# A change to a kernel

A Trainium2 kernel in raw Bass. Each change is traced through the code before it is run; then its result is given, and at the end why.

## The inputs

From the reference program:

~~~python
kernel_name = 'mk_xattn_ffn_d1_seqx_r2_1772a6'
~~~

The reference program's inputs, by name, type and shape:

~~~text
x: float32 [4, 2048, 512]
ctx_1024: float32 [4, 154, 512]
L0_xattn_Wq: float32 [1024, 512]
L0_xattn_Wk: float32 [512, 512]
L0_xattn_Wv: float32 [256, 512]
L0_xattn_Wo: float32 [512, 512]
L0_xattn_lam: float32 []
L0_xattn_g: float32 [512]
L0_ffn_ln1_g: float32 [512]
L0_ffn_ln1_b: float32 [512]
L0_ffn_w1: float32 [2048, 512]
L0_ffn_b1: float32 [2048]
L0_ffn_ln2_g: float32 [2048]
L0_ffn_ln2_b: float32 [2048]
L0_ffn_w2: float32 [512, 2048]
L0_ffn_b2: float32 [512]
~~~

## The kernel

This version passes the check below. Parts that the changes do not touch are left out, as marked.

~~~python
import math
from contextlib import ExitStack
import concourse.bass as bass
from concourse import mybir
F32 = mybir.dt.float32
F16 = mybir.dt.float16
ALU = mybir.AluOpType
ACT = mybir.ActivationFunctionType
AX = mybir.AxisListType
P = 128
D = 512
KD = D // P
BATCH, T, S = 4, 2048, 154
H, KV, DH = 16, 8, 32
HID = 2048
JH = HID // P
TB = 512
TT = TB // P
NBLK = BATCH * T // TB
BLK_PER_BATCH = T // TB
UNITS = 2 * H
KUNITS = 2 * KV
QM = UNITS * DH // P
UPT = P // DH
SR = S - P
SPAD = P + DH
STK = 3 * DH
STKM = STK + 3
MSCALE = 64.0
WSCALE = 256.0
LOG_PSCALE = math.log(1024.0)
VSCALE = 16.0
VC = DH + 1
EPS = 1e-5
LAMBDA_INIT = 0.8 - 0.6 * math.exp(-0.3 * 12)
UPB = 3
TBLK = -(-UNITS // UPB)
# ... lines 38 to 44 stand in the diff
LN1_ROWS_AT = {2: (0,), 3: (1,), 4: (2,), 5: (3,)}
X_HI_AT = {6: (0,), 7: (1,), 8: (2,), 9: (3,)}
X_LO_AT = {7: (0,), 8: (1,), 9: (2,), 10: (3,)}
def tokens(text):
    return [(w[0], int(w[1:])) for w in text.split()]
PE_PROLOGUE = tokens("x0 q0 q1 q2 a0 q3 m0 q4 m1 q5 t0 t1 m2 q6 t2 m3 q7 t3 m4 t4 t5 m5 t6 t7 m6 t8 t9 m7 t10 t11 m8 t12 t13 "
                     "m9 t14 t15 m10 n0")
DVE_PROLOGUE = tokens("x0 a0 t0 t1 t2 t3 m0 t4 t5 m1 t6 t7 m2 t8 m3 t9 t10 m4 t11 m5 t12 t13 m6 t14 t15 m7 m8 m9 m10 n0 n1")
ACT_PROLOGUE = tokens("x0 q0 q1 a0 q2 s0 q3 q4 q5 t0 t1 q6 t2 q7 t3 t4 t5 t6 t7 t8 t9 t10 t11 t12 t13 t14 t15")
POOL_PROLOGUE = tokens("q0 q1 p0 q2 q3 p1 q4 q5 p2 q6 q7 p3")
FIRST = tokens("r1 w0 s0 b0 w1 s1 x1 w2 v0 w3 s2 q0 w4 v1 w5 s3 w6 v2 w7 s4 q1 t0 w8 v3 w9 s5 q2 w10 v4 s6 t1 w11 v5 s7 q3 w12 v6 t2 "
               "w13 v7 w14 w15")
# ... lines 57 to 68 left out
def key_unit(slot):
    u = UPT * ORDER[slot // UPT] + slot % UPT
    return u // H * KV + (u % H) // (H // KV)
# ... lines 72 to 74 left out
def wait(eng, sem, c, per, k):
    if isinstance(c, int) and c * per + k <= 0:
        return
    eng.wait_ge(sem, c * per + k)
# ... lines 79 to 83 left out
def build(nc, x, ctx, wq, wk, wv, wo, lam, g, ln1_g, ln1_b, w1, b1, ln2_g, ln2_b, w2, b2, out):
    x_blk = x.rearrange("b t d -> (b t) d").rearrange("(c s p) d -> c p s d", s=TT, p=P)
    out_blk = out.rearrange("b t d -> (b t) d").rearrange("(c s p) d -> c p s d", s=TT, p=P)
    k_store = nc.dram_tensor("k_store", (STKM, KUNITS, BATCH, SPAD), F16, kind="Internal").ap()
    v_store = nc.dram_tensor("v_store", (BATCH, P, 2 * (KV * DH + QM // 2 * P)), F16, kind="Internal").ap()
    VM = KV * DH
    with ExitStack() as es:
        def sb(name, shape, dt):
            return es.enter_context(nc.sbuf_tensor(name, shape, dt))
        def sem(name):
            return es.enter_context(nc.semaphore(name))
        ps = es.enter_context(nc.psum_tensor("ps", [P, 8, 512], F32))
        B_SREST, B_Q, B_O, B_L = 4, 5, 6, 7
        def row_bank(c, tb):
            return (B_O, B_L, 0, 1)[tb % row_banks(c)]
# ... lines 99 to 105 stand in the diff
            if c == 1 and n == 0:
                return B_Q
            return (B_L, B_Q, B_Q, B_Q, B_L, 0, 1, 0)[n]
        B_H = 4
        wqT_hi, wqT_lo = sb("wqT_hi", [P, KD, 2 * H * DH], F16), sb("wqT_lo", [P, KD, 2 * H * DH], F16)
        woT_hi, woT_lo = sb("woT_hi", [P, KD, D], F16), sb("woT_lo", [P, KD, D], F16)
# ... lines 112 to 128 left out
        k_att = sb("k_att", [P, KUNITS, SPAD], F16)
        MR = QM // 2 * UPT
        v_att = sb("v_att", [P, KV * (VC + DH) + MR * (VC + DH)], F16)
        v_main = v_att[:, 0:KV * VC].rearrange("p (h c) -> p h c", c=VC)
        v_main_lo = v_att[:, KV * VC:KV * (VC + DH)].rearrange("p (h c) -> p h c", c=DH)
        v_rest = v_att[:, KV * (VC + DH):KV * (VC + DH) + MR * VC].rearrange("p (m i c) -> p m i c", i=UPT, c=VC)
        v_rest_lo = v_att[:, KV * (VC + DH) + MR * VC:].rearrange("p (m i c) -> p m i c", i=UPT, c=DH)
        stack_raw = sb("stack_raw", [P, UNITS * TB // 2], F32)
        stack = stack_raw[:].bitcast(F16).rearrange("p (u t) -> p u t", u=UNITS)
# ... lines 138 to 152 left out
        probs = probs_raw.rearrange("p (b n t) -> p b n t", b=2, n=5)
# ... lines 154 to 178 left out
        p_split = [p16[:], attn_raw[:, 3 * TB:8 * TB].bitcast(F16).rearrange("p (e n t) -> p e n t", e=2, n=5)]
# ... lines 180 to 194 left out
        k16 = attn_raw[:, 0:KV * BATCH * SPAD // 2].bitcast(F16).rearrange(
# ... lines 196 to 200 left out
        krows, kshift = k_att[0:2], k_att[0:3]
# ... lines 202 to 213 left out
        s_ident0, s_ident, s_consts = sem("ident_zero"), sem("ident_ready"), sem("consts_ready")
        s_vec, s_vect, s_vecc = sem("vectors_loaded"), sem("vectors_transposed"), sem("vectors_copied")
        s_w = [sem(f"ffn_weights_loaded{n}") for n in range(W_PIECES)]
        s_stage = [sem(f"stage_loaded{n}") for n in range(NSTG)]
        s_tile, s_tile_hi, s_tile_out = sem("tile_transposed"), sem("tile_hi"), sem("tile_out")
        s_gcol = sem("g_scaled")
        s_kv, s_k_hi, s_k_lo = sem("kv_product"), sem("k_hi"), sem("k_lo")
        s_kst, s_vst = sem("k_stored"), [sem(f"v_stored{b}") for b in range(BATCH)]
        s_krst, s_vhi, s_vnew = sem("key_rows_stored"), sem("v_scaled_and_hi"), sem("v_new")
        s_vones, s_sones, s_sone_row = sem("v_ones"), sem("stack_ones"), sem("stack_ones_stored")
        s_krows, s_v0 = sem("key_rows"), sem("v_cleared")
        s_aabs = sem("abs_summed_by_scalar")
        s_abs, s_abssum, s_scale = sem("abs_summed"), sem("abs_total"), sem("scale_step")
        s_round, s_sign, s_ternT, s_ternC = (sem(n) for n in (
            "weights_rounded", "sign_ready", "ternary_transposed", "ternary_copied"))
        s_w2 = sem("w2_transposed")
        s_b1ln, s_l2, s_pick, s_lnrow, s_lncopy, s_spread, s_bias, s_rows = (sem(n) for n in (
            "b1ln_split", "ln2_split", "pick_ready", "ln2_product", "ln2_copied", "ln2_spread", "bias_ready", "rows_ready"))
        s_xin, s_xres, s_katt, s_vatt = (sem(n) for n in (
            "x_in_loaded", "x_res_loaded", "k_att_loaded", "v_att_loaded"))
        s_st1, s_ag1, s_var1, s_rstd1, s_xhat1 = (sem(n) for n in (
            "ln1_stats", "ln1_aggr", "ln1_var", "ln1_rstd", "ln1_rows"))
        s_off1 = sem("ln1_offsets")
        s_xt, s_xt_hi, s_xt_lo = sem("x_transposed"), sem("x_hi"), sem("x_lo")
        s_xr_hi, s_xr32, s_xr_lo, s_xd = sem("x_rows_hi"), sem("x_rows_f32"), sem("x_rows_lo"), sem("x_rows_transposed")
        s_q, s_q_hi, s_q_lo = sem("q_product"), sem("q_hi"), sem("q_lo")
        s_pair_seen = sem("q_pair_seen")
        s_qst = [sem("even_pair_stacked"), sem("odd_pair_stacked")]
# ... lines 242 to 249 stand in the diff
        s_ast, s_aag, s_amq = sem("attn_stats"), sem("attn_aggr"), sem("attn_mean_square")
        s_var2, s_rstd2, s_rsc = sem("rms_var"), sem("rms_rstd"), sem("rms_scaled")
        s_wo, s_mid, s_st2, s_ag2, s_var3, s_rstd3, s_xhat2 = (sem(n) for n in (
            "out_projected", "mid_ready", "ln2_stats", "ln2_aggr", "ln2_var", "ln2_rstd", "ln2_rows"))
        s_ht, s_ht_hi, s_ht_lo = sem("h_transposed"), sem("h_hi"), sem("h_lo")
        s_f1, s_gelu, s_gsq, s_gg_hi, s_gg_lo, s_acc = (sem(n) for n in (
            "hidden", "gelu", "gelu_square", "gelu_hi", "gelu_lo", "gelu_summed"))
        s_f2, s_sums, s_gln, s_rstd4, s_const = (sem(n) for n in (
            "ffn_out", "gelu_sums", "gelu_ln_step", "gelu_rstd", "const_added"))
        s_stored = [sem(f"out_stored{tt}") for tt in range(TT)]
        s_gstep, s_gscaled = sem("gelu_ln_small_step"), sem("gelu_ln_scaled")
# ... lines 261 to 266 left out
        KGRP = [(m, pair) for m in range(KUNITS * DH // P) for pair in range(BATCH // 2)]
# ... lines 268 to 271 left out
        def x_bank(c, tt):
            return (B_Q, B_O, B_L, B_Q)[tt] if c else tt
# ... lines 274 to 285 left out
        def rest_values(b, i):
            rows = slice(DH * i, DH * i + SR)
            part = ps[rows, 6 + b % 2, VM:2 * VM].rearrange("p (m e d) -> p m e d", e=2, d=DH)[:, :, i // 2, :]
            hi, lo = (v_new[b][rows, VM:].bitcast(F16).rearrange(
                "p (h m e d) -> p h m e d", h=2, e=UPT, d=DH)[:, h, :, i, :] for h in range(2))
# ... lines 291 to 328 left out
        def _(sp):
            def setup():
                for n, (src, rows, _, _) in enumerate(tiles):
# ... lines 332 to 351 left out
            def load_keys(b):
                if b:
                    wait(sp, s_s, b * BLK_PER_BATCH, 2 * QM, 0)
                sp.dma_start(k_att[0:STKM], k_store[:, :, b, :]).then_inc(s_katt, 16)
            def load_values(b):
                if b:
                    wait(sp, s_pv, b * BLK_PER_BATCH, QM, 0)
                hi, lo, rest_hi, rest_lo = (v_store[b][:, n0:n1] for n0, n1 in (
                    (0, VM), (VM, 2 * VM), (2 * VM, 2 * VM + MR * DH), (2 * VM + MR * DH, 2 * VM + 2 * MR * DH)))
                sp.dma_start(v_main[:, :, 0:DH], hi.rearrange("p (h d) -> p h d", d=DH)).then_inc(s_vatt, 16)
                sp.dma_start(v_main_lo, lo.rearrange("p (h d) -> p h d", d=DH)).then_inc(s_vatt, 16)
                sp.dma_start(v_rest.rearrange("p m i c -> p (m i) c")[:, :, 0:DH],
                             rest_hi.rearrange("p (h d) -> p h d", d=DH)).then_inc(s_vatt, 16)
                sp.dma_start(v_rest_lo.rearrange("p m i d -> p (m i d)"), rest_lo).then_inc(s_vatt, 16)
            def load_x_in(c):
                if c <= 2:
                    wait(sp, s_xt, c, TT, 0)
# ... lines 369 to 376 stand in the diff
                sp.dma_start_transpose(ternary_out(n)[0], sign_tile(n)).then_inc(s_w2, 16)
            def load_x_res(c, tt):
                if c:
                    wait(sp, s_stored[tt], c, 16, 0)
                sp.dma_start(x_res[:, tt, :], x_blk[c][:, tt, :]).then_inc(s_xres, 16)
            def stack_queries(c, p, before):
                wait(sp, s_q_lo, c, QM, 2 * p + 2)
                if before is not None:
                    sp.sem_inc(s_pair_seen, 1)
                    wait(sp, s_s, before, 2 * QM, 4 * p + 4)
                for i in range(UPT if c else UPT // 2):
                    slots = stack[:, PAIR * p:PAIR * (p + 1), :].rearrange("p (n i) t -> p n i t", n=2)
                    for c3, e in enumerate((0, 1, 0)):
                        sp.dma_start(slots[DH * c3:DH * c3 + DH, :, i, :],
                                     q_pair[p % 2][DH * i:DH * i + DH, :, e, :]).then_inc(s_qst[p % 2], 16)
# ... lines 392 to 397 left out
            def transpose_attn(c, mp):
                wait(sp, s_att_lo, c, KD, mp + 1)
                if c == 0 and mp == 0:
                    sp.wait_ge(s_xt, 2 * TT)
                sp.dma_start_transpose(attn16[:, mp, :, :].rearrange("p e (a t) -> p (e a) t", a=TT),
                                       attn_nat.rearrange("p e t -> p (e t)")).then_inc(s_attT, 16)
            def stack_maxima(c):
                wait(sp, s_nmc, c, 1, 1)
                for e in range(2):
                    sp.dma_start(stack[STK + e:STK + e + 1, :, :],
                                 negmaxT[UNITS * e:UNITS * (e + 1), :]).then_inc(s_nmst, 16)
            def store(c, tt):
                wait(sp, s_out, c, TT, tt + 1)
                sp.dma_start(out_blk[c][:, tt, :], x_res[:, tt, :]).then_inc(s_stored[tt], 16)
            def iteration(i):
                if i:
                    store(i - 1, 0)
                    for tt in range(1, TT):
                        store(i - 1, tt)
                        load_x_res(i, tt - 1)
                    load_x_res(i, TT - 1)
                if i == 0:
                    for p, (n0, n1) in enumerate(((0, 9), (9, 12))):
                        for n in range(n0, n1):
                            transpose_ternary(JH + n)
                        transpose_attn(0, p)
                        stack_queries(1, p, 0)
                    transpose_ternary(JH + 12)
                elif i + 1 < NBLK:
                    for p in range(QATT // 2):
                        transpose_attn(i, p)
                if i + 1 < NBLK and (i + 1) % BLK_PER_BATCH == 0:
                    load_keys((i + 1) // BLK_PER_BATCH)
                if i + 1 < NBLK:
                    transpose_attn(i, KD - 2)
                if i + 2 < NBLK:
                    load_x_in(i + 2)
                if i == 0:
                    for n in range(13, JH):
                        transpose_ternary(JH + n)
                if i + 1 < NBLK:
                    transpose_attn(i, KD - 1)
                if i + 1 < NBLK and (i + 1) % BLK_PER_BATCH == 0:
                    load_values((i + 1) // BLK_PER_BATCH)
                if i + 1 < NBLK:
                    for p in range(0 if i else QATT // 2, QM // 2):
                        stack_queries(i + 1, p, i)
                    if i + 2 < NBLK:
                        transpose_rows(i + 2)
                    stack_maxima(i + 1)
                else:
                    for mp in range(KD):
                        transpose_attn(i, mp)
            setup()
            for p in range(QM // 2):
                stack_queries(0, p, None)
                if p == 1:
                    sp.wait_ge(s_sones, 1)
                    sp.dma_start(stack[STKM - 1:STKM, :, :], stack_ones).then_inc(s_sone_row, 16)
                if p == 0:
                    load_x_in(1)
            sp.wait_ge(s_sign, JH - 2)
            for tt in range(TT):
                load_x_res(0, tt)
            stack_maxima(0)
            for i in range(NBLK):
                iteration(i)
            for tt in range(TT):
                store(NBLK - 1, tt)
            for tt in range(TT):
                sp.wait_ge(s_stored[tt], NBLK * 16)
        @block.gpsimd
        def _(pool):
            def store_keys(m):
                pool.wait_ge(s_k_lo, 2 * m + 2)
                for c3, e in enumerate((0, 0, 1)):
                    dst = k_store[DH * c3:DH * c3 + DH, UPT * m:UPT * m + UPT, :, :]
                    pool.dma_start(dst.rearrange("d u b s -> u d (b s)"), k16[:, m, e, :, :].rearrange(
                        "p b s -> p (b s)")).then_inc(s_kst, 16)
            def setup():
# ... lines 478 to 484 left out
                for b in range(BATCH):
                    pool.dma_start(k_store[STK:STKM, :, b, :], kshift).then_inc(s_krst, 16)
                for m in range(KUNITS // UPT):
                    store_keys(m)
            def stack_queries(p):
                wait(pool, s_q_lo, 0, QM, 2 * p + 2)
                slots = stack[:, PAIR * p:PAIR * (p + 1), :].rearrange("p (n i) t -> p n i t", n=2)
                for i in range(UPT // 2, UPT):
                    for c3, e in enumerate((0, 1, 0)):
                        pool.dma_start(slots[DH * c3:DH * c3 + DH, :, i, :],
                                       q_pair[p % 2][DH * i:DH * i + DH, :, e, :]).then_inc(s_qst0[p % 2], 16)
# ... lines 496 to 501 left out
            def power_half(c, n):
                cols = slice(n * TT // 2, (n + 1) * TT // 2)
                wait(pool, s_var3, c, 2, n + 1)
                pool.tensor_tensor(rstd[:, 2, cols], var[:, 2, cols], neghalf[:, cols], ALU.pow).then_inc(s_rstd3, 1)
            def q_lo(c, n):
                wait(pool, s_q_hi, c, QM, n + 1)
# ... lines 508 to 518 stand in the diff
                    pool.wait_ge(s_rows, 2)
                for tt in tts:
                    pool.tensor_tensor(x_res[:, tt, :], x_res[:, tt, :], out_const[:], ALU.add).then_inc(s_const, 1)
            def sum_gelu(c, j):
                wait(pool, s_gsq, c, JH, j + 1)
                if j == 1:
                    wait(pool, s_sums, c, 1, 0)
                    wait(pool, s_pv, c, QM, QM)
# ... lines 527 to 531 left out
                        ins = pool.tensor_tensor(acc[:, e, :], acc[:, e, :], src[:, j % NG, :], ALU.add)
                ins.then_inc(s_acc, 1)
            def iteration(i):
                ahead, ahead2 = i < NBLK - 1, i < NBLK - 2
                for what, n in ATTEND if i else FIRST:
                    if what == "r":
                        power(0, s_var1, s_rstd1, n)
# ... lines 539 to 546 stand in the diff
                power_half(i, 0)
                if ahead:
                    q_lo(i + 1, QATT)
                power_half(i, 1)
                wait(pool, s_xhat2, i, TT, TT)
                if ahead2:
                    power(0, s_var1, s_rstd1, i + 2)
                if ahead:
                    for n in range(QATT + 1, QM):
# ... lines 556 to 568 left out
            for i in range(NBLK):
                iteration(i)
            add_constant(NBLK - 1, range(TT))
            power(3, s_gln, s_rstd4, NBLK - 1)
        @block.scalar
        def _(act):
            def setup():
                act.wait_ge(s_consts, 1)
                for n, (_, rows, kind, at) in enumerate(tiles):
                    act.wait_ge(s_tile, n + 1)
                    bank = ps[:, n % 4, :].rearrange("p (k r) -> p k r", k=KD)
                    if kind == "ctx":
                        b, r = at
                        act.copy(ctxT[:, :, b, r:r + rows], bank[:, :, 0:rows]).then_inc(s_tile_hi, 1)
                    elif kind in ("wk", "wv"):
                        dst = wkT if kind == "wk" else wvT
                        act.copy(dst[:, :, at * P:(at + 1) * P], bank).then_inc(s_tile_hi, 1)
# ... lines 586 to 593 left out
                    for g in keys_beside(n):
# ... lines 595 to 599 left out
                        act.copy(k16[:, m, 0, 2 * pair:2 * pair + 2, 0:S], src).then_inc(s_k_hi, 1)
# ... lines 601 to 623 left out
            def x_hi(c, tts=range(TT)):
                for tt in tts:
                    wait(act, s_xt, c, TT, tt + 1)
                    act.copy(xrows16[:, 0, :, tt * P:(tt + 1) * P],
                             ps[:, x_bank(c, tt), :].rearrange("p (k t) -> p k t", k=KD)).then_inc(s_xt_hi, 1)
            def q_hi(c, n):
# ... lines 630 to 635 left out
                act.mul(q32[:, n % 2, :], ps[:, query_bank(c, n), :], 1.0 / WSCALE).then_inc(s_q32, 1)
                wait(act, s_q32, c, QM, n + 1)
                act.copy(q_pair[p % 2][:, n % 2, 0, :], q32[:, n % 2, :]).then_inc(s_q_hi, 1)
            def exponentials(c, gi):
                buf, split = gi % 2, p_split[gi % 2]
                wait(act, s_s, c, 2 * QM, 2 * gi + 1)
                if gi == 0 and 0 < c < NBLK - 1:
                    wait_rows(act, s_xt, s_xd, c + 1)
                if gi >= 2:
# ... lines 645 to 655 stand in the diff
                act.copy(attn_nat[:, 0, :], attn.rearrange("p t d -> p (t d)")).then_inc(s_att_hi, 1)
            def h_hi(c):
                wait(act, s_ht, c, 1, 1)
                for k in range(KD):
                    act.activation(rows16[:, 0, k, :], ps[:, B_H + k, :], ACT.Identity,
                                   scale=g1_col[:, k:k + 1]).then_inc(s_ht_hi, 1)
            def gelu(c, j):
# ... lines 663 to 665 left out
                if j >= NG:
                    wait(act, s_acc, c, JH - 1, max(1, j - NG))
                    wait(act, s_gg_lo, c, JH, j - NG + 1)
                act.activation(gelu_t[:, j % NG, :], ps[:, B_H + j % 2, :], ACT.Gelu, bias=bias1[:, j:j + 1],
                               scale=wstep[:, 0:1]).then_inc(s_gelu, 1)
                wait(act, s_gelu, c, JH, j + 1)
# ... lines 672 to 687 left out
            def ternary_copy(n):
# ... lines 689 to 692 left out
                act.copy(dst, src).then_inc(s_ternC, 1)
# ... lines 694 to 698 left out
            def x_rows_hi(c, tts):
                for tt in tts:
                    wait(act, s_xr32, c - 2, TT, tt + 1)
                    act.copy(x_split(tt)[:, 0, :], x_in[:, tt, :]).then_inc(s_xr_hi, 1)
            def load_table(function):
                act.activation(table[:, 1:2], table[:, 0:1], function)
            def iteration(i):
                ahead, ahead2 = i < NBLK - 1, i < NBLK - 2
                for what, n in ATTEND if i else FIRST:
# ... lines 708 to 715 left out
                    elif what == "q" and ahead:
# ... lines 717 to 719 left out
                if ahead:
                    for n in range(QATT, QEARLY):
                        q_hi(i + 1, n)
                h_hi(i)
                if ahead:
# ... lines 725 to 732 left out
                load_table(ACT.Exp)
            setup()
            for what, n in ACT_PROLOGUE:
                if what == "s":
                    for ahead in range(SIGNS_AHEAD):
                        ternary_sign(ahead)
# ... lines 739 to 746 left out
            for i in range(NBLK):
                iteration(i)
        @block.vector
        def _(dve):
# ... lines 751 to 757 left out
            def setup():
# ... lines 759 to 764 left out
                dve.memset(k16.rearrange("p m e b s -> p (m e b) s")[:, :, S:SPAD], 0.0)
# ... lines 766 to 771 left out
                dve.memset(v_main[:, :, DH], 1.0).then_inc(s_vones, 1)
                for i in range(UPT):
                    dve.memset(v_rest[DH * i:DH * i + SR, :, i, DH], 1.0).then_inc(s_vones, 1)
                dve.wait_ge(s_krows, 2)
                dve.memset(kshift[:, :, S:SPAD], 0.0).then_inc(s_krows, 1)
                dve.wait_ge(s_ident, 2)
                dve.tensor_copy(ident16[:], ident[:]).then_inc(s_consts, 1)
                for n, (_, rows, kind, at) in enumerate(tiles):
# ... lines 780 to 782 left out
                    if kind == "wq":
                        dve.wait_ge(s_tile_hi, n + 1)
                        cols = slice(at * P, (at + 1) * P)
                        dve.scalar_tensor_tensor(wqT_lo[:, :, cols], bank, WSCALE, wqT_hi[:, :, cols],
                                                 ALU.mult, ALU.subtract).then_inc(s_tile_out, 1)
                    elif kind == "wo":
                        dve.wait_ge(s_tile_hi, n + 1)
                        cols = slice(at * P, (at + 1) * P)
                        for k in range(KD):
                            ins = dve.scalar_tensor_tensor(woT_lo[:, k, cols], bank[:, k, :], g_col[:, k:k + 1],
                                                           woT_hi[:, k, cols], ALU.mult, ALU.subtract)
                        ins.then_inc(s_tile_out, 1)
                    for g in keys_beside(n):
# ... lines 796 to 798 left out
                        dve.tensor_tensor(k16[:, m, 1, 2 * pair:2 * pair + 2, 0:S], src,
                                          k16[:, m, 0, 2 * pair:2 * pair + 2, 0:S], ALU.subtract).then_inc(s_k_lo, 1)
# ... lines 801 to 804 left out
                    for b in values_beside(n):
# ... lines 806 to 810 left out
                        dve.scalar_tensor_tensor(lo, src, VSCALE, hi, ALU.mult, ALU.subtract).then_inc(s_vnew, 1)
                        for i in range(UPT):
                            src, hi, lo = rest_values(b, i)
                            dve.scalar_tensor_tensor(lo, src, VSCALE, hi, ALU.mult, ALU.subtract).then_inc(s_vnew, 1)
# ... lines 815 to 819 left out
            def weight_scales():
# ... lines 821 to 827 left out
                dve.tensor_tensor(b1ln16[:, :, 1], b1ln_col, b1ln16[:, :, 0], ALU.subtract).then_inc(s_b1ln, 1)
                dve.wait_ge(s_l2, 1)
                for e, col in ((0, g2_col), (1, b2ln_col)):
                    ins = dve.tensor_tensor(ln2_16[:, e, 1, :], col[:], ln2_16[:, e, 0, :], ALU.subtract)
# ... lines 832 to 887 left out
            def ln1_rows(c):
                wait(dve, s_rstd1, c, 1, 1)
                for tt in range(TT):
                    rows = (x_in if c >= 2 else x_in0)[:, tt, :]
                    dve.tensor_scalar(rows, rows, mv[:, 0, tt, 0:1], rstd[:, 0, tt:tt + 1],
                                      ALU.subtract, ALU.mult).then_inc(s_xhat1, 1)
            def x_lo(c, tts=range(TT)):
                for tt in tts:
                    wait(dve, s_xt_hi, c, TT, tt + 1)
                    cols = slice(tt * P, (tt + 1) * P)
                    dve.tensor_tensor(xrows16[:, 1, :, cols], ps[:, x_bank(c, tt), :].rearrange("p (k t) -> p k t", k=KD),
                                      xrows16[:, 0, :, cols], ALU.subtract).then_inc(s_xt_lo, 1)
            def x_rows_lo(c, tts):
                for tt in tts:
                    wait(dve, s_xr_hi, c - 2, TT, tt + 1)
                    dve.tensor_tensor(x_split(tt)[:, 1, :], x_in[:, tt, :], x_split(tt)[:, 0, :],
                                      ALU.subtract).then_inc(s_xr_lo, 1)
# ... lines 905 to 911 left out
            def split_maxima(c):
# ... lines 913 to 916 left out
                wait(dve, s_nmhi, c, 1, 1)
                dve.scalar_tensor_tensor(negmax16[:, :, 1, :], negmax, 1.0 / MSCALE, negmax16[:, :, 0, :],
                                         ALU.mult, ALU.subtract).then_inc(s_nmlo, 1)
            def copy_maxima(c):
                wait(dve, s_nmt, c, 1, 1)
                wait(dve, s_nmst, c, 32, 0)
# ... lines 923 to 934 stand in the diff
                wait(dve, s_pv, c, QM, gi + 1)
                dve.reciprocal(l_inv[:, odd, :, :], sums[:, :, :, DH]).then_inc(s_inv, 1)
                wait(dve, s_inv, c, QM, gi + 1)
                wait(dve, s_att, c, KD, mp)
                if odd:
                    wait(dve, s_att_hi, c, KD, mp)
                dve.tensor_tensor(o_norm[odd].rearrange("p (b u d) -> p b u d", b=2, d=DH), sums[:, :, :, 0:DH],
                                  l_inv[:, odd, :, :].unsqueeze(3).broadcast_to([P, 2, 2 * UPT, DH]),
                                  ALU.mult).then_inc(s_norm, 1)
                if odd:
                    wait(dve, s_norm, c, QM, gi + 1)
                    dve.scalar_tensor_tensor(o_norm[1], o_norm[1], neglam[:, 0:1], o_norm[0],
                                             ALU.mult, ALU.add).then_inc(s_att, 1)
                    wait(dve, s_att, c, KD, mp + 1)
                    for tt in range(TT):
                        ins = dve.bn_stats(attn_stats[:, tt, mp, :], attn[:, tt, :])
                    ins.then_inc(s_ast, 1)
            def attn_lo(c, mp):
                wait(dve, s_att_hi, c, KD, mp + 1)
                dve.tensor_tensor(attn_nat[:, 1, :], attn.rearrange("p t d -> p (t d)"), attn_nat[:, 0, :],
                                  ALU.subtract).then_inc(s_att_lo, 1)
# ... lines 956 to 966 left out
            def mid_rows(c, ahead2):
# ... lines 968 to 976 left out
                def mid(half):
                    for tt in (2 * half, 2 * half + 1):
# ... lines 979 to 981 left out
                def variances(half):
                    tts = slice(2 * half, 2 * half + 2)
                    for tt in (2 * half, 2 * half + 1):
                        wait(dve, s_mid, c, TT, tt + 1)
                        dve.bn_stats(stats[:, 1, tt, :], x_res[:, tt, :]).then_inc(s_st2, 1)
                    wait(dve, s_st2, c, TT, 2 * half + 2)
                    dve.memset(gate[:], 0.0)
                    for tt in (2 * half, 2 * half + 1):
                        ins = dve.bn_aggr(mv[:, 1, tt, :], stats[:, 1, tt, :])
                    ins.then_inc(s_ag2, 1)
                    wait(dve, s_ag2, c, 2, half + 1)
# ... lines 993 to 998 left out
                for tt in range(TT):
                    wait(dve, s_rstd3, c, 2, tt // 2 + 1)
                    dve.tensor_scalar(xhat[:, tt, :], x_res[:, tt, :], mv[:, 1, tt, 0:1], rstd[:, 2, tt:tt + 1],
                                      ALU.subtract, ALU.mult).then_inc(s_xhat2, 1)
            def h_lo(c):
                for k in range(KD):
                    wait(dve, s_ht_hi, c, KD, k + 1)
                    dve.scalar_tensor_tensor(rows16[:, 1, k, :], ps[:, B_H + k, :], g1_col[:, k:k + 1],
                                             rows16[:, 0, k, :], ALU.mult, ALU.subtract).then_inc(s_ht_lo, 1)
            def gelu_lo(c, j):
                wait(dve, s_gg_hi, c, JH, j + 1)
                dve.scalar_tensor_tensor(gg16[:, j, 1, :], gelu_t[:, j % NG, :], g2_col[:, j:j + 1],
                                         gg16[:, j, 0, :], ALU.mult, ALU.subtract).then_inc(s_gg_lo, 1)
            def gelu_norm(c):
# ... lines 1013 to 1018 left out
                dve.scalar_tensor_tensor(var_g[:], ps[:, B_H, TT:2 * TT], 1.0 / HID, meansq_g[:], ALU.mult,
                                         ALU.subtract).then_inc(s_gstep, 1)
                wait(dve, s_gstep, c, G, 3)
                dve.tensor_scalar(var[:, 3, :], var_g[:], EPS, None, ALU.add).then_inc(s_gln, 1)
# ... lines 1023 to 1026 left out
            def add_ffn(c, tt, bank):
# ... lines 1028 to 1031 left out
                dve.scalar_tensor_tensor(x_res[:, tt, :], ps[:, bank, :], scale_g[:, tt:tt + 1], x_res[:, tt, :],
                                         ALU.mult, ALU.add).then_inc(s_y, 1)
            def add_shift(c, tt):
                wait(dve, s_gscaled, c, 1, 1)
                wait(dve, s_y, c, TT, tt + 1)
# ... lines 1037 to 1040 left out
            def iteration(i):
                ahead, ahead2 = i < NBLK - 1, i < NBLK - 2
# ... lines 1043 to 1045 left out
                for what, n in ATTEND if i else FIRST:
                    if what == "s":
                        probs_lo(i, n)
# ... lines 1049 to 1073 left out
                for j in range(JH):
                    beside = maxima_beside(j) if ahead else []
# ... lines 1076 to 1084 left out
                    if ahead and j == TLAST:
                        split_maxima(i + 1)
                if ahead:
# ... lines 1088 to 1103 left out
            for i in range(NBLK):
                iteration(i)
            gelu_norm(NBLK - 1)
            for tt in range(TT):
                add_ffn(NBLK - 1, tt, tt)
                add_shift(NBLK - 1, tt)
        @block.tensor
        def _(pe):
            def setup():
                pe.wait_ge(s_ident, 2)
                for n, (_, rows, kind, at) in enumerate(tiles):
# ... lines 1115 to 1137 left out
                    for b in values_beside(n):
# ... lines 1139 to 1146 left out
                        for k in range(KD):
                            for i in range(UPT):
                                ins = pe.matmul(bank[DH * i:DH * i + SR, VM:2 * VM], ctxT[:, k, b, P:S], wvT[:, k, :],
# ... lines 1150 to 1161 left out
            def ternary(n):
# ... lines 1163 to 1168 left out
                for k in range(KD):
                    cols = slice(k * P, (k + 1) * P)
                    ins = pe.matmul(ps[:, bank, cols], tile[:, cols], ident16[:], start=True, stop=True)
                ins.then_inc(s_ternT, 1)
            def bias_vector():
                pe.wait_ge(s_ternC, JH)
                wait(pe, s_q32, 0, QM, QM)
# ... lines 1176 to 1181 left out
            def output_vectors(j):
                if j == VECTORS_AT[1]:
                    pe.wait_ge(s_l2, 2)
                    wait(pe, s_q32, 1, QM, QM)
# ... lines 1186 to 1204 left out
                    for k in range(KD):
                        ins = pe.transpose(ps[:, x_bank(c, tt), k * P:(k + 1) * P], rows[:, k * P:(k + 1) * P], ident[:])
                    ins.then_inc(s_xt, 1)
            def queries(c, n):
                m = ORDER[n]
                wait_rows(pe, s_xt_lo, s_xd, c)
# ... lines 1211 to 1216 stand in the diff
                    else:
                        wait(pe, s_q32, c, QM, n)
                elif 2 <= n < 4:
                    wait(pe, s_q32, c, QM, n)
                elif n == 4:
                    wait(pe, s_norm, c - 1, QM, QM)
                elif 5 <= n < 7:
                    wait(pe, s_mid, c - 1, TT, n - 4)
                elif n == 7:
                    wait(pe, s_q32, c, QM, 6)
                for k in range(KD):
                    cols = slice(m * P, (m + 1) * P)
                    ins = split_product(ps[:, query_bank(c, n), :], wqT_hi[:, k, cols], wqT_lo[:, k, cols], xrows16[:, 0, k, :],
                                        xrows16[:, 1, k, :], k == 0, k == KD - 1)
                ins.then_inc(s_q, 1)
            def row_scores(c, tb):
# ... lines 1233 to 1241 left out
                elif tb == 2:
                    wait(pe, s_q32, c, QM, QM)
                for w, u in enumerate(range(u0, u1)):
                    ins = pe.matmul(ps[:, row_bank(c, tb), w * S:(w + 1) * S], stack[0:STK, u, tt * P:(tt + 1) * P],
                                    k_att[0:STK, key_unit(u), 0:S], start=True, stop=True)
# ... lines 1247 to 1251 left out
                                       negmax16[:, tt, :, :].rearrange("p e u -> p (e u)"), ident16[:])
                ins.then_inc(s_nmt, 1)
            def scores(c, gi):
                if gi == 0:
                    wait(pe, s_nmst, c, 32, 32)
                    if c == 0:
# ... lines 1258 to 1283 stand in the diff
                    if c == 0:
                        wait(pe, s_xt_lo, 1, TT, TT)
                    elif c < NBLK - 1:
                        wait(pe, s_q32, c + 1, QM, 1)
                for tt in range(TT):
                    cols = slice(tt * P, (tt + 1) * P)
                    o = ps[:, B_O + tt // 2, tt % 2 * UPT * VC:(tt % 2 + 1) * UPT * VC].rearrange("p (i c) -> p i c", c=VC)
                    pe.matmul(o, split[:, 0, 4, cols], v_rest[:, mp, :, :], start=(tt % 2 == 0), stop=False)
                    pe.matmul(o, split[:, 1, 4, cols], v_rest[:, mp, :, :], start=False, stop=False)
                    pe.matmul(o[:, :, 0:DH], split[:, 0, 4, cols], v_rest_lo[:, mp, :, :], start=False, stop=False)
                    for i in range(UPT):
                        kv = (UPT * mp + i) // (H // KV)
                        pe.matmul(o[:, i, :], split[:, 0, i, cols], v_main[:, kv, :], start=False, stop=False)
                        pe.matmul(o[:, i, :], split[:, 1, i, cols], v_main[:, kv, :], start=False, stop=False)
                        ins = pe.matmul(o[:, i, 0:DH], split[:, 0, i, cols], v_main_lo[:, kv, :], start=False,
                                        stop=(tt % 2 == 1 and i == UPT - 1))
                ins.then_inc(s_pv, 1)
            def out_projection(c, tt, pairs):
                wait(pe, s_attT, c, 16 * KD, 16 * (pairs[-1] + 1))
                cols = slice(tt * P, (tt + 1) * P)
# ... lines 1304 to 1308 left out
            def h_transposes(c):
                if c == 0:
                    pe.wait_ge(s_w2, 16 * JH)
                if c < NBLK - 1:
                    wait(pe, s_q32, c + 1, QM, 5)
                else:
                    wait(pe, s_y, c - 1, TT, TT)
# ... lines 1316 to 1320 left out
            def hidden(c, j):
                if j >= 2:
                    wait(pe, s_gelu, c, JH, j - 1)
                for k in range(KD):
                    if j == 0:
                        wait(pe, s_ht_lo, c, KD, k + 1 if k else 2)
                    for e in range(2):
                        ins = pe.matmul(ps[:, B_H + j % 2, :], w1T[:, k, j * P:(j + 1) * P], rows16[:, e, k, :],
                                        start=(k == 0 and e == 0), stop=(k == KD - 1 and e == 1))
                ins.then_inc(s_f1, 1)
# ... lines 1331 to 1339 stand in the diff
                if js[-1] == JH - 1:
                    ins.then_inc(s_f2, 1)
            def ffn_step(c, j, banks):
                wait(pe, s_gg_lo, c, JH, j + 1)
                for tt, bank in enumerate(banks):
                    for e in range(2):
# ... lines 1346 to 1349 left out
            def gelu_sums(c):
                wait(pe, s_acc, c, JH - 1, JH - 1)
                wait(pe, s_gelu, c, JH, JH - 1)
# ... lines 1353 to 1357 left out
            def iteration(i):
                ahead, ahead2 = i < NBLK - 1, i < NBLK - 2
                for what, n in ATTEND if i else FIRST:
                    if what == "s":
                        scores(i, n)
                    elif what == "b":
                        bias_vector()
                    elif what == "x":
                        pe.wait_ge(s_bias, 2)
# ... lines 1367 to 1381 stand in the diff
                        queries(i + 1, n)
                for tt in range(TT):
                    out_projection(i, tt, (0, 1, 2))
                for tt in range(TT):
                    out_projection(i, tt, (3,))
                if ahead:
                    for n in range(QATT, QEARLY):
                        queries(i + 1, n)
                h_transposes(i)
# ... lines 1391 to 1397 stand in the diff
                    if i == 0:
                        output_vectors(j)
                    for tb in beside[:2]:
                        row_scores(i + 1, tb)
                    if j >= FLAG:
                        ffn_step(i, j - FLAG, banks)
                    for tb in beside[2:]:
                        row_scores(i + 1, tb)
                for j in range(JH - FLAG, JH):
                    ffn_step(i, j, banks)
# ... lines 1408 to 1424 left out
            for i in range(NBLK):
                iteration(i)
            gelu_sums(NBLK - 1)
# ... lines 1428 to 1446 left out
~~~

## The check

Each version is built for the chip and then run in the instruction-level simulator with its race detector on. The run must end, and the outputs must be finite and agree with the reference within bounds. A version can fail by a data race, a semaphore race, a deadlock, NaN or inf, wrong values, a read of memory that it has not written, or a refusal by the build. The simulator fills memory that was never written with NaN and refuses most reads of bytes that still belong to an earlier tile.

## Change 1, to the kernel above

~~~diff
--- before.py
+++ after.py
@@ -38,7 +38,10 @@
 NT = TT * TBLK
 ORDER = [m for p in range(QM // 2) for m in (p, p + QM // 2)]
 ATTEND = [(w[0], int(w[1:] or 0)) for w in (
-    "e2 g f2 y0 y1 y2 s0 q0 z0 z1 z2 s1 h3 v0 s2 i3 v1 y3 z3 s3 q1 v2 s4 q2 t0 v3 s5 q3 v4 s6 t1 v5 s7 v6 t2 v7").split()]
+    "e1 c g e2 s0 e3 y0 y1 q0 s1 h1 v0 z0 z1 s2 h2 v1 y2 s3 q1 t0 z2 v2 s4 h3 v3 s5 h4 t1 y3 v4 s6 q2 z3 v5 s7 t2 q3 v6 v7").split()]
+LATE1 = 0
+LATE = {("e", 1): (1, LATE1, 10), ("e", 2): (1, 10, 14), ("e", 3): (1, 14, JH),
+        ("h", 1): (2, 0, 8), ("h", 2): (2, 8, JH), ("h", 3): (3, 0, 8), ("h", 4): (3, 8, JH)}
 QATT, QEARLY = 4, 7
 FLAG = 3
 NG = 3
@@ -99,7 +102,9 @@
         def row_banks(c):
             return 2 if c < 2 else 4
         def ffn_bank(tt):
-            return 2 + tt if tt < 2 else B_Q
+            return (2, 3, B_Q, B_Q)[tt]
+        def upper_banks(c, gi):
+            return slice(2, 5) if gi or c == 0 else slice(5, 8)
         def query_bank(c, n):
             if c == 0:
                 return TT - 1 if n % 2 else B_Q
@@ -242,8 +247,8 @@
         s_qst0 = [sem("even_pair_stacked_by_pool"), sem("odd_pair_stacked_by_pool")]
         s_t, s_tmax, s_nmhi, s_nmlo, s_nmt, s_nmc, s_nmst = (sem(n) for n in (
             "row_scores", "row_max", "negmax_hi", "negmax_lo", "negmax_transposed", "negmax_copied", "negmax_stacked"))
-        s_s, s_p, s_p_hi, s_r_hi, s_lo_dve, s_lo_pool, s_pv, s_inv, s_norm, s_att = (sem(n) for n in (
-            "scores", "probs", "probs_hi", "rest_probs_hi", "probs_lo_by_dve", "probs_lo_by_pool", "values_done", "inverse_sum",
+        s_s, s_p, s_p_hi, s_p_lo, s_pv, s_inv, s_norm, s_att = (sem(n) for n in (
+            "scores", "probs", "probs_hi", "probs_lo", "values_done", "inverse_sum",
             "values_normed", "attn_ready"))
         s_q32, s_y, s_out = sem("q_copied"), sem("ffn_out_read"), sem("out_ready")
         s_attT, s_att_hi, s_att_lo = sem("attn_transposed_by_dma"), sem("attn_hi"), sem("attn_lo")
@@ -369,8 +374,7 @@
                 else:
                     wait(sp, s_xr_lo, c - 2, TT, 0)
                 if c >= 2:
-                    wait(sp, s_lo_dve, c - 2, QM, QM - 1)
-                    wait(sp, s_lo_pool, c - 2, QM, QM - 1)
+                    wait(sp, s_p_lo, c - 2, QM, QM - 1)
                 sp.dma_start(x_in if c >= 2 else x_in0, x_blk[c]).then_inc(s_xin, 16)
             def transpose_ternary(n):
                 sp.wait_ge(s_sign, n + 1)
@@ -508,11 +512,6 @@
                 pair = q_pair[n // 2 % 2]
                 pool.tensor_tensor(pair[:, n % 2, 1, :], q32[:, n % 2, :], pair[:, n % 2, 0, :],
                                    ALU.subtract).then_inc(s_q_lo, 1)
-            def probs_lo(c, gi):
-                wait(pool, s_p_hi, c, 2 * QM, 2 * gi + 1)
-                split = p_split[gi % 2]
-                pool.tensor_tensor(split[:, 1, 0:2, :], probs[:, gi % 2, 0:2, :], split[:, 0, 0:2, :],
-                                   ALU.subtract).then_inc(s_lo_pool, 1)
             def add_constant(c, tts):
                 wait(pool, s_xhat2, c, TT, TT)
                 if c == 0:
@@ -539,8 +538,6 @@
                     elif what == "g" and i:
                         add_constant(i - 1, range(TT))
                         power(3, s_gln, s_rstd4, i - 1)
-                    elif what == "s":
-                        probs_lo(i, n)
                     elif what == "q" and ahead:
                         q_lo(i + 1, n)
                 power(1, s_var2, s_rstd2, i)
@@ -645,11 +642,10 @@
                     wait(act, s_pv, c, QM, gi - 1)
                 act.activation(probs[:, buf, 0:2, :], ps[:, 0:2, :], ACT.Exp).then_inc(s_p, 1)
                 wait(act, s_s, c, 2 * QM, 2 * gi + 2)
-                act.activation(probs[:, buf, 2:5, :], ps[:, 2:5, :], ACT.Exp).then_inc(s_p, 1)
-                for half in range(2):
+                act.activation(probs[:, buf, 2:5, :], ps[:, upper_banks(c, gi), :], ACT.Exp).then_inc(s_p, 1)
+                for half, slices in enumerate((slice(0, 2), slice(2, 5))):
                     wait(act, s_p, c, 2 * QM, 2 * gi + half + 1)
-                    act.copy(split[:, 0, 2 * half:2 * half + 2, :],
-                             probs[:, buf, 2 * half:2 * half + 2, :]).then_inc(s_p_hi, 1)
+                    act.copy(split[:, 0, slices, :], probs[:, buf, slices, :]).then_inc(s_p_hi, 1)
             def attn_hi(c, mp):
                 wait(act, s_att, c, KD, mp + 1)
                 wait(act, s_attT, c, 16 * KD, 16 * mp)
@@ -923,12 +919,11 @@
                 dve.tensor_copy(negmaxT, ps[0:2 * UNITS, B_O, 0:TB // 2].bitcast(F16)).then_inc(s_nmc, 1)
             def probs_lo(c, gi):
                 buf, split = gi % 2, p_split[gi % 2]
-                wait(dve, s_p, c, 2 * QM, 2 * gi + 2)
-                dve.tensor_copy(split[:, 0, 4, :], probs[:, buf, 4, :]).then_inc(s_r_hi, 1)
-                wait(dve, s_p_hi, c, 2 * QM, 2 * gi + 2)
-                wait(dve, s_r_hi, c, QM, gi + 1)
-                dve.tensor_tensor(split[:, 1, 2:5, :], probs[:, buf, 2:5, :], split[:, 0, 2:5, :],
-                                  ALU.subtract).then_inc(s_lo_dve, 1)
+                for half, slices in enumerate((slice(0, 2), slice(2, 5))):
+                    wait(dve, s_p_hi, c, 2 * QM, 2 * gi + half + 1)
+                    ins = dve.tensor_tensor(split[:, 1, slices, :], probs[:, buf, slices, :], split[:, 0, slices, :],
+                                            ALU.subtract)
+                ins.then_inc(s_p_lo, 1)
             def normalise(c, gi):
                 mp, odd = divmod(gi, 2)
                 sums = ps[:, B_O:B_L + 1, 0:2 * UPT * VC].rearrange("p b (u c) -> p b u c", c=VC)
@@ -1211,6 +1206,8 @@
                 if c == 0:
                     if n >= 2:
                         wait(pe, s_q32, c, QM, n - 1)
+                elif n == 0 and c >= 2:
+                    wait(pe, s_p, c - 1, 2 * QM, 2)
                 elif n == 1:
                     if c >= 2:
                         wait(pe, s_y, c - 2, TT, TT)
@@ -1258,26 +1255,29 @@
                         pe.wait_ge(s_ternC, JH)
                         pe.wait_ge(s_sone_row, 16)
                     if c:
-                        wait(pe, s_gln, c - 1, 1, 1)
-                        wait(pe, s_y, c - 1, TT, 2)
+                        wait(pe, s_gelu, c - 1, JH, JH)
                     if 0 < c < NBLK - 1:
                         wait_rows(pe, s_xt_lo, s_xd, c + 1)
+                elif gi == 1 and c:
+                    wait(pe, s_p, c, 2 * QM, 1)
+                    wait(pe, s_gln, c - 1, 1, 1)
+                    wait(pe, s_y, c - 1, TT, 2)
                 else:
                     wait(pe, s_p, c, 2 * QM, 2 * gi)
+                upper = upper_banks(c, gi).start
                 for i in range(UPT):
                     u = UPT * gi + i
-                    ins = pe.matmul(ps[:, i, :], k_att[0:STKM, key_unit(u), 0:P], stack[0:STKM, u, :], start=True, stop=True)
+                    ins = pe.matmul(ps[:, i if i < 2 else upper + i - 2, :], k_att[0:STKM, key_unit(u), 0:P], stack[0:STKM, u, :], start=True, stop=True)
                     if i == 1:
                         ins.then_inc(s_s, 1)
                 for i in range(UPT):
                     u = UPT * gi + i
-                    ins = pe.matmul(ps[DH * i:DH * i + DH, B_SREST, :], k_att[0:STKM, key_unit(u), P:SPAD],
+                    ins = pe.matmul(ps[DH * i:DH * i + DH, upper + 2, :], k_att[0:STKM, key_unit(u), P:SPAD],
                                     stack[0:STKM, u, :], start=True, stop=True)
                 ins.then_inc(s_s, 1)
             def values(c, gi):
                 mp, split = ORDER[gi] % (QM // 2), p_split[gi % 2]
-                wait(pe, s_lo_dve, c, QM, gi + 1)
-                wait(pe, s_lo_pool, c, QM, gi + 1)
+                wait(pe, s_p_lo, c, QM, gi + 1)
                 wait(pe, s_norm, c, QM, gi)
                 if gi == 0:
                     pe.wait_ge(s_vatt, 64 * (c // BLK_PER_BATCH + 1))
@@ -1331,9 +1331,11 @@
             def ffn_late(c, tt, js):
                 for j in js:
                     if j == 0 and tt == 2:
-                        wait(pe, s_gelu, c, JH, JH)
-                    elif j == 0:
+                        wait(pe, s_p, c + 1, 2 * QM, 2)
+                    elif j == 0 and tt > 2:
                         wait(pe, s_y, c, TT, tt)
+                    elif tt == 1:
+                        wait(pe, s_gg_lo, c, JH, j + 1)
                     for e in range(2):
                         ins = pe.matmul(ps[:, ffn_bank(tt), :], gg16[:, j, e, tt * P:(tt + 1) * P], w2T[:, j, :],
                                         start=(j == 0 and e == 0), stop=(j == JH - 1 and e == 1))
@@ -1367,15 +1369,11 @@
                         x_transposes(n)
                     elif what == "v":
                         values(i, n)
-                    elif what == "e" and i:
-                        ffn_late(i - 1, n, range(JH // 4))
+                    elif (what, n) in LATE and i:
+                        tt, j0, j1 = LATE[what, n]
+                        ffn_late(i - 1, tt, range(j0, j1))
+                    elif what == "c" and i:
                         transpose_maxima(i)
-                    elif what == "f" and i:
-                        ffn_late(i - 1, n, range(JH // 4, JH))
-                    elif what == "h" and i:
-                        ffn_late(i - 1, n, range(JH // 2))
-                    elif what == "i" and i:
-                        ffn_late(i - 1, n, range(JH // 2, JH))
                     elif what == "g" and i:
                         gelu_sums(i - 1)
                     elif what == "q" and ahead:
@@ -1391,7 +1389,7 @@
                 if ahead:
                     for n in range(QEARLY, QM):
                         queries(i + 1, n)
-                banks = (2, 3) if ahead else range(TT)
+                banks = (2,) if ahead else range(TT)
                 for j in range(JH):
                     beside = maxima_beside(j) if ahead else []
                     hidden(i, j)
~~~

### Trace

1. The diff, in order.
- Schedule: `ATTEND` is rewritten; `LATE1` and `LATE` map e1..e3 and h1..h4 to (tt, j0, j1).
- Banks: `ffn_bank` gives (2, 3, 5, 5). `upper_banks` gives 5..7 for gi 0 with c > 0, else 2..4.
- Semaphores: `s_r_hi`, `s_lo_dve`, `s_lo_pool` go and `s_p_lo` arrives.
- `load_x_in`: one wait on `s_p_lo`.
- Pool: `probs_lo` and its "s" token go.
- ACT: the second exponential reads `upper_banks`; the hi copies cover slices 0:2 and 2:5.
- DVE `probs_lo`: two subtractions, one increment of `s_p_lo`.
- PE `queries`: new `s_p` wait for n 0, c >= 2.
- PE `scores`: new waits for gi 0 and gi 1, new upper banks. `values` waits on `s_p_lo`.
- PE `ffn_late`: new waits. PE iteration: `LATE` lookup, a "c" token, `banks = (2,)`.

2. Do all FFN products get covered? tt=0 runs in `ffn_step` on bank 2, since `banks = (2,)` while ahead. tt=1 takes j 0..9, 10..13, 14..15 under e1, e2, e3. tt=2 takes 0..7 and 8..15 under h1, h2; tt=3 the same under h3, h4. Each has j=0 with start and j=15 with stop. For the last block, `range(TT)` computes all four. Coverage is complete.

3. probs_lo rework. ACT copies slices 0:2 after `s_p` 2gi+1 and 2:5 after 2gi+2, raising `s_p_hi` twice per gi. DVE waits 2gi+1 then 2gi+2, so both hi halves exist, slice 4 included, which ACT now writes instead of DVE. The dropped `s_r_hi` has no printed waiter left. `s_p_lo` rises once per gi on the second subtraction; `values` waits gi+1. VectorE is strict FIFO, as the Trainium skill's TensorE page states of its queue, so the increment on the later subtraction also follows the first. Operands are SBUF tensors in the same partitions. The waits in `load_x_in` ask for (c-2)*8+7 on a semaphore rising 8 per block: consistent in count. This closes.

4. Does scores gi 0 at i=1 collide in banks 0, 1, 5, 6, 7? Row scores use 6, 7, 0, 1. They feed the maxima that are split, transposed into bank 6, copied (`s_nmc`) and stacked; `scores` waits `s_nmst` 32c+32, so the readers of those banks are done. Queries of block c in banks 5, 7, 0, 1 were copied out before their queries could be stacked for row scores. `0 < c < NBLK - 1` adds `wait_rows` for x of c+1. Bank 4, still holding hidden output or gelu sums, is not touched by gi 0. ACT reads `upper_banks(1, 0)` = 5..7, matching PE. In block 0 both sides use 2..4. Closed by `upper_banks` being common to both.

5. gi 1 goes back to banks 2..4. It waits `s_p` 16c+1 for banks 0 and 1, `s_gln` c for bank 4's sums, and `s_y` 4(c-1)+2 for banks 2 and 3. On PE, e3 ends tt=1 before s1, and y0, y1 stand before s1 in the list, so two increments of `s_y` are reachable. The gelu sums are issued at "g", before s1. The gi 1 wait on `s_p` names only the first activation, but the upper banks of gi 0 are 5..7, which gi 1 does not write. This closes.

6. Bank 7 for query 0: `query_bank(c, 0)` is 7 for c >= 2, and s0 put the rest scores there. The new line `wait(pe, s_p, c - 1, 2 * QM, 2)` at c=2 asks for 16+2 = 18, the second exponential of block 1, gi 0, which read 5..7. Then v0 writes banks 6 and 7 after `s_q32` c+1, 1. Closed by those two waits.

7. Bank 5 for tt=2: h1 stands after s1, and j=0, tt=2 waits `s_p` (c+1)*16+2; with c = 0 that is 18, so gi 0's read of bank 5 is over. h2 finishes tt=2 and gives that tile's `s_f2`. This closes.

8. Bank 5 is also query 1's bank (`query_bank` entry 1 is `B_Q`). Is q1 ordered against tt=2 and tt=3? The retained wait in `queries` is, for n == 1 and c >= 2:
`wait(pe, s_y, c - 2, TT, TT)`.
At iteration i=1 the call is `queries(2, 1)`, so the threshold is 0*4+4 = 4. `s_y` rises once in `add_ffn`, after the product of that tt has been read from its bank, so 4 means tt=0, 1, 2 and 3 of block 0 have all been added.

9. Position of q1 on PE. The new list reads "... s2 h2 v1 y2 s3 q1 t0 z2 v2 s4 h3 v3 s5 h4 t1 y3 ...". The removed list read "h3 v0 s2 i3 v1 y3 z3 s3 q1", so tt=3 was complete before q1. Now h3 and h4, the whole tt=3 product (`LATE` entries (3, 0, 8) and (3, 8, JH)), come after q1. PE runs `for what, n in ATTEND`, its waits execute in stream order, and `queries` issues the wait before its matmuls. When PE reaches q1 only tt=0, 1, 2 can have been produced.

10. Could the fourth increment come from somewhere else? The printed users count four per block: `wait(pe, s_y, c, TT, tt)` and `wait(pe, s_y, c - 1, TT, 2)` treat it as TT per block, and the only printed increment is in `add_ffn`. tt=3 needs the stop matmul at j=15, in h4, which raises `s_f2`. The lines of `add_ffn` before its operation are left out, but the wait in `ffn_late` for tt=3, `wait(pe, s_y, c, TT, tt)` = 3, confirms that at h3 only three increments are expected. Also, y3 stands after v2 and v3 in the list. The lines mapping these tokens on DVE are left out; if they follow the list, `normalise` waits `s_pv`, which PE raises only after q1, a second obstacle.

11. Follow it at i=1: `s_y` reaches 1 (y0), 2 (y1), 3 (y2). PE waits for 4 at q1. ACT's q1 needs PE's query product and v2, s4, h3 never issue. Nothing on any other engine can write tt=3. The token runs because `ahead` holds at i=1 (NBLK = 16). The cycle is q1 -> fourth `s_y` -> h4 -> PE past q1.

12. Earlier stops or faults? Iteration 0 uses `FIRST`, whose "w", "r", "b" handling is not altered; `queries(1, 1)` takes the `s_q32` branch. At i=1, e1 waits `s_gg_lo` per j, all of them raised in iteration 0's FFN loop, and bank 3's older scores were read before gelu ran on the same ACT queue. DVE's s0 before y0 needs only gi 0, which does not wait on `s_y`. h1 and h2 close as in step 7. No race appears before the stop.

13. Weighing. The bank moves and the merged `s_p_lo` are sound as printed. The one fault is certain on every schedule: q1 at i=1 waits for four `s_y` increments while the fourth depends on h3 and h4 later in PE's own stream. The forecast is a deadlock in iteration 1, before any output comparison.

Verdict before the run: it deadlocks (chance of passing: 3 in 100).

### Result

The version deadlocked.

~~~text
DeadlockException: Deadlock detected!
simulate(): machine quiescent with 39 timeline(s) still parked — deadlock:
  core 0 I-15756: parked on SemWait { wait: SyncWait { sync_type: semaphore, id: 198, ant_name: Some("ffn_out_read"), wait_mode: sem_ge_imm, wait_value: Some(4), wait_reg: None }, receive_overhead_ns: 29 }
  core 0 I-1898: parked on SemWait { wait: SyncWait { sync_type: semaphore, id: 175, ant_name: Some("q_hi"), wait_mode: sem_ge_imm, wait_value: Some(18), wait_reg: None }, receive_overhead_ns: 35 }
~~~

## Trying a fix

Steps 8 to 11 found it: I-15756 awaits 4 on `ffn_out_read`; I-1898 awaits `q_hi` 18 = 2*8+2, query 1 of block 2. Moving q1 behind h4 and y3 keeps the needed wait. z3 likewise goes before t1, which needs SP past `store(i - 1, 3)`.

~~~diff
--- before.py
+++ after.py
@@ -39,5 +39,5 @@
 ORDER = [m for p in range(QM // 2) for m in (p, p + QM // 2)]
 ATTEND = [(w[0], int(w[1:] or 0)) for w in (
-    "e1 c g e2 s0 e3 y0 y1 q0 s1 h1 v0 z0 z1 s2 h2 v1 y2 s3 q1 t0 z2 v2 s4 h3 v3 s5 h4 t1 y3 v4 s6 q2 z3 v5 s7 t2 q3 v6 v7").split()]
+    "e1 c g e2 s0 e3 y0 y1 q0 s1 h1 v0 z0 z1 s2 h2 v1 y2 s3 t0 z2 v2 s4 h3 v3 s5 h4 y3 z3 q1 t1 v4 s6 q2 v5 s7 t2 q3 v6 v7").split()]
 LATE1 = 0
 LATE = {("e", 1): (1, LATE1, 10), ("e", 2): (1, 10, 14), ("e", 3): (1, 14, JH),
~~~

Bank 5 now serves tt=2, tt=3, then queries 1 to 3; the wait for 4 and the `s_q32` waits order the queries. `attn_hi(c, 1)` waits for `transpose_attn(i, 0)`, which SP issues after four stores, likely freed by z0 to z3; z3 no longer stands behind t1. The risk is a wait in the left-out token handlers or query copies that assumes another order. A pass is likelier than not. Chance of passing: 76 in 100.

The patched version passed the check.

The run confirms that with q1 behind y3 the wait for 4 is met; the patched version was not run on a chip. The patch cures the fault. It gives up query 1's place ahead of tt=3. "z3 likewise goes before t1" rests on a guess at left-out token handlers, and no run tested that move alone. Waiting for 3 at n == 1, with tt=3 and query 2 guarded in turn, may be another way.

## Why change 1 failed

The rule comes from the code: a wait cannot precede, in its own stream, the work that satisfies it. Before the change the list kept this, with h3, i3 and y3 all ahead of q1, so the wait for all four tiles was met before query 1 took bank 5. The old list also had z3 ahead of t0, which, if DVE follows the list, kept SP's four stores from waiting on later tokens.

A chip would hang too: the debugging page of the Trainium skill lists an unsatisfiable set of semaphore waits as a cause of hangs.

The trace in hindsight. Steps 8, 9 and 11 decided it. Step 4 is loose where it says that row scores use 6, 7, 0, 1: for block 1 `row_banks` gives 2, so they use only 6 and 7, and its conclusion stands. Its closing ground is also incomplete: bank 5 last held the hidden product of j = 15, and the new wait on `s_gelu` for JH orders gi 0 after the read of it. Step 13 is likely false in "The one fault": `attn_hi(1, 1)` waits on `s_attT` for 64+16 = 80, which SP can supply only after `store(0, 3)` has seen `s_out` at 4, while the change put z3 after t1. If DVE and ACT follow the list, which rests on left-out lines, that is a second cycle. The patched version moves z3 ahead of t1, so its pass does not show whether that cycle was real.

To carry over. When tokens of a shared schedule are moved, recompute each cumulative wait against the increments that can arrive without any work placed after it in the same stream, and check every engine whose order is hard-coded outside that schedule, here SP's stores and transposes.
